# Gated latent cross-attention with rotary keys, then a ternary-weight feed-forward

A Trainium2 kernel in raw Bass, and a series of changes to it. Each change is traced through the code, then its result is given.

The kernel runs eight row tiles (`F` = 8) of four head-group steps each (`N` = 32), with one hand-ordered instruction queue per engine. The tensor engine projects, scores, transposes and multiplies into a few shared PSUM banks; the scalar engine takes exponentials, `Tanh`, `Gelu` and copies; the vector engine does maxima, moments, quantisation and residuals; the pool engine adds the rotary halves, normalises probabilities and takes roots. The feed-forward of a tile is spread over the following three tiles, so that most of its stages for the last three tiles fall into an `after` function on each of the four compute queues. Counting semaphores such as `z_done`, `h_moments` and `xq_ready` order the queues, and a wait on one of these names the count that the awaited tile, or half of it, brings. A flag read at run time chooses between a narrow body with one key tile and a wide body with two.

## The inputs

The reference program's inputs, by name, type and shape:

~~~text
x: float32 [4, 256, 256]
ctx_2048: float32 [4, 256, 256]
itok_BxS_0_1023: int32 [4, 256]
g_xattn: float32 [1]
g_ffn: float32 [1]
L0_xattn_W_kvc: float32 [256, 64]
L0_xattn_W_dq: float32 [256, 96]
L0_xattn_W_uq: float32 [96, 2048]
L0_xattn_W_qr: float32 [96, 1024]
L0_xattn_W_uk: float32 [64, 2048]
L0_xattn_W_kr: float32 [64, 64]
L0_xattn_W_uv: float32 [64, 2048]
L0_xattn_W_o: float32 [2048, 256]
L0_ffn_w1: float32 [1024, 256]
L0_ffn_b1: float32 [1024]
L0_ffn_ln_g: float32 [1024]
L0_ffn_ln_b: float32 [1024]
L0_ffn_w2: float32 [256, 1024]
L0_ffn_b2: float32 [256]
~~~

## The kernel

This version passes the check below. Parts that the changes do not touch are left out, as marked.

~~~python
from contextlib import ExitStack
import numpy as np
import concourse.bass as bass
from concourse import mybir
B, S, D = 4, 256, 256
H, HD, R = 16, 128, 64
KVC, QC = 64, 96
INNER = 1024
LOOKBACK = 8
P = 128
TILES = S // P
DC = D // P
IC = INNER // P
PAIRS = H // 2
GROUP = 4
STEPS = H // GROUP
F = B * TILES
N = F * STEPS
AHEAD = 2
SCALE = float(1.0 / np.sqrt(np.float32(HD + R)))
NEG = -1e30
EPS = 1e-5
MAGIC = 12582912.0
QMAX = 127.0
EYE, IOTA, COS, SIN, CONSTS = 0, P, P + S, P + 3 * S, P + 4 * S
# ... lines 26 to 38 left out
def build(nc, x, ctx_kv, itok, g_xattn, g_ffn, W_kvc, W_dq, W_uq, W_qr, W_uk, W_kr, W_uv, W_o,
          w1, b1, ln_g, ln_b, w2, b2, consts, out):
    fp32, bf16, i32 = mybir.dt.float32, mybir.dt.bfloat16, mybir.dt.int32
    ALU, ACT, AX = mybir.AluOpType, mybir.ActivationFunctionType, mybir.AxisListType
    KT = S // P
    with ExitStack() as stack:
        def sb(name, shape, dt=fp32):
            return stack.enter_context(nc.sbuf_tensor(name, shape, dt))
        def ps(name, shape, dt=fp32):
            return stack.enter_context(nc.psum_tensor(name, shape, dt))
        def sem(name):
            return stack.enter_context(nc.semaphore(name))
# ... lines 51 to 129 left out
        VAR, RSTD, SQ, MS, RRMS, AMAX, YMAX, FLOOR, QMUL = range(9)
# ... lines 131 to 133 left out
        def xs(i):
            return x_small[:, i:i + 1]
        def hs(i):
            return h_small[:, i:i + 1]
# ... lines 138 to 226 left out
        def behind(f, k, d):
            return (f, k - d) if k >= d else (f - 1, k - d + STEPS)
        def ahead(f, k):
            return (f, k + AHEAD) if k + AHEAD < STEPS else (f + 1, k + AHEAD - STEPS)
        def step_no(f, k):
            return f * STEPS + k
        def choose(eng, main):
            eng.wait_ge(wide_ready, 1)
            w = eng.value_load(wide[0:1, 0:1], min_val=0, max_val=1)
            with eng.If(w == 0):
                main(1)
            with eng.Else():
                main(KT)
        def run_tiles(body, after):
            for f in range(F):
                body(f)
            after()
        def slot(c):
            return 1 if c == F - 2 else 0
        def last_tile(c):
            return c == F - 1
        def down_bank(c):
            return bank_pair[:, 0:D] if last_tile(c) else bank_ff[:, 0, 0:D]
        def there(f, lag):
            return 0 <= f - lag < F
        def turn_lag(kts):
            return 2 if kts == 1 else 1
        def prob_of(n, kts):
            return prob_narrow[:, n % (2 * KT), :, :] if kts == 1 else prob_wide[:, n % 2, :, :]
        def prob_slots(kts):
            return 2 * KT if kts == 1 else 2
        def score_banks(k, kts):
            banks = bank_score[:, k % 2, :] if kts == 1 else bank_score[:, :, :].rearrange("p i s -> p (i s)")
            return banks.rearrange("p (h s) -> p h s", h=GROUP)
        groups = ((0, TILES), (TILES, 2 * TILES), (2 * TILES, F))
        def load_group(load, dst, src, i, name):
            lo, hi = groups[i]
            load(dst[:, lo:hi, :], src[:, lo:hi, :], f"{name}{i}")
        def input_banks(b):
            return bank_score if b % 2 == 0 else bank_ff
        def fold_bank(i):
            return bank_prob if i % 2 == 0 else bank_lat
        def square_dist(i):
            return z[:, i // (F // 2), i % (F // 2) * S:(i % (F // 2) + 1) * S]
# ... lines 271 to 273 left out
            def load(dst, src, name):
                sp.dma_start(dst, src).then_inc(in_sems[name], 16)
# ... lines 276 to 306 left out
        def _(pool):
            rope = R // 2
            pool.wait_ge(consts_made, 1)
            def input_root(b):
                lo, hi = b * TILES, (b + 1) * TILES
                pool.wait_ge(a_var_ready, b + 1)
                nc.gpsimd.tensor_tensor(a_root[:, lo:hi], a_var[:, lo:hi], half_neg[:, lo:hi], ALU.pow).then_inc(a_root_ready, 1)
# ... lines 314 to 323 left out
            def add_rope(even, odd, add_even, add_odd, s):
                pool.wait_ge(pair_turned, s + 1)
                nc.gpsimd.tensor_tensor(odd, odd, add_odd, ALU.add).then_inc(pair_half, 1)
                pool.wait_ge(pair_half, s + 1)
                nc.gpsimd.tensor_tensor(even, even, add_even, ALU.add).then_inc(pair_done, 1)
                pool.wait_ge(pair_done, s + 1)
            for b in range(B):
                add_rope(kcat[KVC:P, b, 0, :], kcat[0:R, b, 1, :], turned[KVC:P, b % 2, :], turned[0:R, b % 2, :], b)
            def add_rope_step(f, k):
                t = turned[:, k % 2, :].rearrange("p (j s) -> p j s", j=2)
                add_rope(qcat[KVC:P, k, :, 0, :], qcat[0:R, k, :, 1, :], t[KVC:P, :, :], t[0:R, :, :], B + step_no(f, k))
# ... lines 335 to 337 left out
            def link(ins):
                links["n"] += 1
                ins.then_inc(pool_link, 1)
                pool.wait_ge(pool_link, links["n"])
            def small(dst, a, b, op):
                return nc.gpsimd.tensor_tensor(dst, a, b, op)
            neg_half, pos_half, eps1 = half_neg[:, 0:1], half[:, 0:1], eps[:, 0:1]
            def floor_and_root(small_of, floor_ready):
                link(small(small_of(FLOOR), small_of(MS), pos_half, ALU.pow))
                nc.gpsimd.tensor_scalar(small_of(FLOOR), small_of(FLOOR), 1e-5 / QMAX, 1.0, ALU.mult, ALU.mult).then_inc(floor_ready, 1)
                link(small(small_of(RRMS), small_of(MS), neg_half, ALU.pow))
            def root_hq(c):
                pool.wait_ge(h_sumsq, c + 1)
                link(small(hs(MS), hs(SQ), eps1, ALU.add))
                floor_and_root(hs, h_floor)
            def root_x(c):
                pool.wait_ge(x_moments, c + 1)
                link(nc.gpsimd.tensor_scalar(xs(VAR), x_mv[:, 1:2], EPS, EPS, ALU.add, ALU.mult))
                link(small(xs(MS), xs(VAR), x_mv[:, 1:2], ALU.add))
                floor_and_root(xs, x_floor)
            def dequantise(small_of, layer, deq, scale_ready, count, deq_ready):
                pool.wait_ge(scale_ready, count)
                nc.gpsimd.tensor_scalar(deq, small_of(YMAX), small_of(RRMS), wmean[:, layer:layer + 1],
                                        ALU.mult, ALU.mult).then_inc(deq_ready, 1)
            def root_h(c):
                pool.wait_ge(h_moments, c + 1)
                link(small(hs(VAR), h_mv[:, 1:2], eps1, ALU.add))
                small(hs(RSTD), hs(VAR), neg_half, ALU.pow).then_inc(h_rstd, 1)
            def feed_forward(f, k):
                if k == 1 and there(f, 3):
                    root_hq(f - 3)
                    dequantise_h(f - 3)
                if k == 2 and there(f, 1):
                    root_x(f - 1)
                    dequantise_x(f - 1)
                if k == 3 and there(f, 2):
                    root_h(f - 2)
            def dequantise_x(c):
                dequantise(xs, 0, x_deq[:, 0:1], x_scale, c + 1, x_deq_ready)
            def dequantise_h(c):
                dequantise(hs, 1, h_deq[:, 0:1], h_scale, c + 1, h_deq_ready)
            def normalise(f, k, kts):
                n = step_no(f, k)
                pool.wait_ge(rsum_done, n + 1)
                p = prob_of(n, kts)
                nc.gpsimd.tensor_tensor(p, p, rsum[:, k % 2, :].unsqueeze(2).broadcast_to([P, GROUP, kts * P]),
                                        ALU.mult).then_inc(prob_scaled, 1)
            def body(f, kts):
                for k in range(STEPS):
                    if step_no(f, k) >= 1:
                        normalise(*behind(f, k, 1), kts)
                    if step_no(f, k) + AHEAD < N:
                        add_rope_step(*ahead(f, k))
                    feed_forward(f, k)
            def after(kts):
                normalise(F - 1, STEPS - 1, kts)
                root_x(F - 1)
                dequantise_x(F - 1)
                root_h(F - 2)
                root_hq(F - 3)
                dequantise_h(F - 3)
                root_h(F - 1)
                root_hq(F - 2)
                dequantise_h(F - 2)
                root_hq(F - 1)
                dequantise_h(F - 1)
            start = links["n"]
            def main(kts):
                links["n"] = start
                run_tiles(lambda f: body(f, kts), lambda: after(kts))
            choose(pool, main)
        @block.scalar
        def _(act):
            def load(dst, src, name):
                act.dma_start(dst, src).then_inc(in_sems[name], 16)
            ctx_v = ctx_kv.rearrange("b (t p) d -> p (b t) d", p=P)
            load_group(load, ctx_all, ctx_v, 0, "ctx")
# ... lines 415 to 417 left out
            def copy_x(b):
                act.wait_ge(xT_ready, b + 1)
                if b >= 2:
                    act.wait_ge(qc_ready, b - 1)
                nc.scalar.copy(xnT[:, b % 2, :, :], input_banks(b)[:, 0, :].rearrange("p (c s) -> p c s", c=DC)).then_inc(xT_copied, 1)
            def copy_latents(b):
                act.wait_ge(kvc_ready, b + 1)
                nc.scalar.copy(kcat[0:KVC, b, 0, :], bank_lat[0:KVC, 0:S])
                nc.scalar.copy(kcat[KVC:P, b, 1, :], bank_lat[KVC:P, 0:S]).then_inc(kvc_copied, 1)
                act.wait_ge(qc_ready, b + 1)
                nc.scalar.activation(qcT[:, b * S:(b + 1) * S], bank_prob[0:QC, 0:S], ACT.Copy,
                                     scale=SCALE).then_inc(qc_copied, 1)
            def copy_keys(b):
                act.wait_ge(kvk_ready, b + 1)
                nc.scalar.copy(kvc1[:, b * KT:(b + 1) * KT, 0:KVC],
                               bank_prob[:, S:S + KT * KVC].rearrange("p (t c) -> p t c", t=KT)).then_inc(kvk_copied, 1)
            def square_dists(b):
                for i in range(b * TILES, (b + 1) * TILES):
                    last = nc.scalar.activation(square_dist(i), iota, ACT.Square, bias=neg_seg[:, i:i + 1])
                last.then_inc(dist_ready, 1)
            act.wait_ge(consts_made, 1)
            nc.scalar.activation(tgate[:, 0:1], eps[:, 0:1], ACT.Exp)
            copy_x(0)
            copy_latents(0)
            for b in range(1, B):
                copy_x(b)
                copy_keys(b - 1)
                if b == 1:
                    act.wait_ge(seg_ready, 1)
                    act.wait_ge(in_sems["rope"], 16)
                square_dists(b - 1)
                copy_latents(b)
            copy_keys(B - 1)
            square_dists(B - 1)
            for i in range(H // 4):
                act.wait_ge(wt_ready, i + 1)
                if i >= 2:
                    act.wait_ge(fold_ready, i - 1)
                nc.scalar.copy(wuqT[:, i % 2, :, :], input_banks(i)[:, 0, 0:4 * QC].rearrange("p (h c) -> p h c", h=4))
                nc.scalar.copy(wukvT[:, 4 * i:4 * i + 4, :],
                               input_banks(i)[:, 1, :].rearrange("p (h c) -> p h c", h=4)).then_inc(wt_copied, 1)
            act.wait_ge(in_sems["gate0"], 16)
            act.wait_ge(in_sems["gate1"], 16)
            nc.scalar.activation(tgate[:, :], gates[:, :], ACT.Tanh).then_inc(gates_done, 1)
            def prepare(f, k):
                if f == 0 and k < 2:
                    name, src, room = (("w1", w1_sb, w1q), ("w2", w2_sb, w2q))[k]
                    act.wait_ge(in_sems[name], 16)
                    nc.scalar.activation(room[:, :], src[:, :, :].rearrange("p c n -> p (c n)"), ACT.Abs,
                                         accum_out=wabs[:, k:k + 1]).then_inc(wabs_ready, 1)
                if f == 1:
                    act.wait_ge(wqT_ready, k + 1)
                    src = bank_ff[:, 1, :].bitcast(bf16)
                    dst = w1T[:, k, :] if k < 2 else w2T[:, 4 * (k - 2):4 * (k - 1), :]
# ... lines 472 to 474 left out
            def copy_x1(c):
                act.wait_ge(xqT_ready, c + 1)
                nc.scalar.activation(xqT[:, :, :], bank_ff[:, 1, 0:D].rearrange("p (c s) -> p c s", c=DC),
                                     ACT.Copy, bias=-MAGIC).then_inc(xqT_copied, 1)
            def tanh(c):
                for i, part in enumerate(halves):
                    act.wait_ge(z_done, 2 * c + i + 1)
                    nc.scalar.activation(tanh_z[:, part], z[:, slot(c), part], ACT.Tanh, scale=0.5).then_inc(tanh_done, 1)
            def gelu(c, scale=0.5):
                for i, part in enumerate(halves):
                    act.wait_ge(silu_done, 2 * c + i + 1)
                    nc.scalar.activation(z[:, slot(c), part], z[:, slot(c), part], ACT.Gelu, scale=scale).then_inc(gelu_done, 1)
            def silu(c):
                for i, part in enumerate(halves):
                    act.wait_ge(z_done, 2 * c + i + 1)
                    nc.scalar.activation(z[:, slot(c), part], z[:, slot(c), part], ACT.Silu).then_inc(silu_done, 1)
            def sum_squares(c):
                act.wait_ge(h_ready, c + 1)
                nc.scalar.activation(junk[:, :], h[:, slot(c), :], ACT.Square, scale=float(INNER) ** -0.5,
                                     accum_out=hs(SQ)).then_inc(h_sumsq, 1)
            def copy_h(c, r):
                act.wait_ge(hqT_ready, 2 * c + r + 1)
                nc.scalar.activation(hqT[:, 4 * r:4 * r + 4, :], bank_ff[:, 1 - r, :].rearrange("p (c s) -> p c s", c=4),
                                     ACT.Copy, bias=-MAGIC).then_inc(hqT_copied, 1)
            def copy_latT(f, k):
                act.wait_ge(lat_ready, step_no(f, k) + 1)
                if f > 0:
                    act.wait_ge(attn_ready, f)
                nc.scalar.copy(latT[:, 2 * k:2 * k + 2, :],
                               bank_lat[:, 0:2 * P].rearrange("p (j s) -> p j s", j=2)).then_inc(latT_copied, 1)
            def copy_probT(f, k, kts):
                n = step_no(f, k)
                if n >= 2:
                    act.wait_ge(lat_ready, n - 1)
                for kt in range(kts):
                    act.wait_ge(probT_ready, n * kts + kt + 1)
                    nc.scalar.copy(probT[:, k % 2, kt, :, :],
                                   bank_prob[:, :].rearrange("p (h s) -> p h s", h=GROUP)).then_inc(probT_copied, 1)
            def exponentials(f, k, kts):
                n = step_no(f, k)
                src = score_banks(k, kts)
                act.wait_ge(max_done, n + 1)
                if n >= prob_slots(kts):
                    act.wait_ge(probT_ready, (n - prob_slots(kts) + 1) * kts)
                if n >= 2:
                    act.wait_ge(rsum_done, n - 1)
                for j in range(GROUP):
                    last = nc.scalar.activation(prob_of(n, kts)[:, j, :], src[:, j, :], ACT.Exp,
                                                bias=neg_max[:, k % 2, j:j + 1], accum_out=esum[:, k % 2, j:j + 1])
                last.then_inc(exp_done, 1)
            def main(kts):
                lag = turn_lag(kts)
                def body(f):
                    for k in range(STEPS):
# ... lines 529 to 533 left out
                            copy_x1(f - 2)
                        if k == 3 and there(f, 3):
                            copy_h(f - 3, 1)
                        if k == 1 and there(f, 3):
                            sum_squares(f - 3)
                        if f < F:
                            exponentials(f, k, kts)
                        prepare(f, k)
                        if k == 1 and there(f, 2):
                            tanh(f - 2)
                        if k == 2 and there(f, 3):
                            copy_h(f - 3, 0)
                        if k == 2 and there(f, 2):
                            gelu(f - 2)
                def after():
                    copy_latT(F - 1, STEPS - 1 - lag)
                    copy_x1(F - 2)
                    for k in range(STEPS - lag, STEPS):
                        copy_probT(F - 1, k, kts)
                        copy_latT(F - 1, k)
                    silu(F - 2)
                    gelu(F - 2, 1.0)
                    copy_x1(F - 1)
                    sum_squares(F - 3)
                    silu(F - 1)
                    gelu(F - 1, 1.0)
                    for r in range(2):
                        copy_h(F - 3, r)
                    sum_squares(F - 2)
                    for r in range(2):
                        copy_h(F - 2, r)
                    sum_squares(F - 1)
                    for r in range(2):
                        copy_h(F - 1, r)
                run_tiles(body, after)
            choose(act, main)
        @block.tensor
        def _(pe):
# ... lines 572 to 607 left out
            def keys(b):
                pe.wait_ge(kvc_copied, b + 1)
                if b:
                    pe.wait_ge(pair_turned, b)
                else:
                    pe.wait_ge(kweights, 2)
# ... lines 614 to 633 left out
            def transpose_weights(i):
                banks = input_banks(i)
                if i >= 2:
                    pe.wait_ge(wt_copied, i - 1)
                for j in range(4):
                    nc.tensor.transpose(banks[:, 0, j * QC:(j + 1) * QC], wuq[:, 4 * i + j, :], eye[0:QC, 0:QC])
                    last = nc.tensor.transpose(banks[:, 1, j * P:(j + 1) * P], wuk_wuv[:, 4 * i + j, :], eye)
                last.then_inc(wt_ready, 1)
            def fold(i):
                pe.wait_ge(wt_copied, i + 1)
                if i >= 2:
                    pe.wait_ge(fold_copied, i - 1)
                for j in range(4):
                    last = nc.tensor.matmul(fold_bank(i)[0:QC, j * KVC:(j + 1) * KVC], wuqT[:, i % 2, j, :], wukvT[:, 4 * i + j, 0:KVC],
                                            start=True, stop=True)
                last.then_inc(fold_ready, 1)
# ... lines 650 to 671 left out
            pe.wait_ge(far_ready, 1)
            nc.tensor.matmul(bank_ff[0:1, 0, 0:P], farthest[:, 0:1], eye, start=True, stop=True).then_inc(far_turned, 1)
            pe.wait_ge(fold_copied, 2)
            project(0, 1)
            pe.wait_ge(wide_ready, 1)
            pe.wait_ge(fold_copied, H // 4)
            def prepare_end(f, k):
                if f == 0:
                    if k == 1:
                        pe.wait_ge(in_sems["wo"], 16)
                        pe.wait_ge(wt_copied, H // 4)
                    if k in (1, 2):
                        for i in (2 * k - 2, 2 * k - 1):
                            if i >= 2:
                                pe.wait_ge(m_copied, i - 1)
                            for j in range(4):
                                hh = 4 * i + j
                                last = nc.tensor.matmul(bank_ff[(j % 2) * KVC:(j % 2 + 1) * KVC, i % 2, (j // 2) * D:(j // 2 + 1) * D],
                                                        wukvT[:, hh, KVC:P], wo[:, hh, :], start=True, stop=True)
                            last.then_inc(m_ready, 1)
                    if k == 2:
                        pe.wait_ge(wabs_ready, 2)
                        pe.wait_ge(m_copied, H // 4)
                        nc.tensor.matmul(bank_ff[:, 1, 0:2], ones[:, :], wabs[:, :], start=True, stop=True).then_inc(wtot_ready, 1)
            def transpose_ternary(f, k):
                if f == 1:
                    pe.wait_ge(wq_ready, 1 if k < 2 else 2)
                    if k:
                        pe.wait_ge(wqT_copied, k)
                    dst = bank_ff[:, 1, :].bitcast(bf16)
                    for j in range(8):
                        if k < 2:
                            src = w1q[:, j * D + k * P:j * D + (k + 1) * P]
                        else:
                            ic, dc = 4 * (k - 2) + j // 2, j % 2
                            src = w2q[:, dc * INNER + ic * P:dc * INNER + (ic + 1) * P]
                        last = nc.tensor.transpose(dst[:, j * P:(j + 1) * P], src, eye_b[:, :])
                    last.then_inc(wqT_ready, 1)
            def scores(f, k, kts):
                n = step_no(f, k)
                lag = 1 if kts == 1 else 0
                if n > lag:
                    pe.wait_ge(exp_done, n - lag)
                pe.wait_ge(pair_done, B + n + 1)
                per = GROUP // kts
# ... lines 717 to 728 left out
            def transpose_probs(f, k, kts):
                n = step_no(f, k)
                pe.wait_ge(prob_scaled, n + 1)
                for kt in range(kts):
                    if n * kts + kt > 0:
                        pe.wait_ge(probT_copied, n * kts + kt)
                    for j in range(GROUP):
                        last = nc.tensor.transpose(bank_prob[:, j * P:(j + 1) * P], prob_of(n, kts)[:, j, kt * P:(kt + 1) * P], eye)
                    last.then_inc(probT_ready, 1)
            def values(f, k, kts):
                n = step_no(f, k)
                b = f // TILES
                pe.wait_ge(probT_copied, (n + 1) * kts)
                if n > 0:
                    pe.wait_ge(latT_copied, n)
                for kt in range(kts):
                    for o in range(2):
                        last = nc.tensor.matmul(bank_lat[o * KVC:(o + 1) * KVC, 0:2 * P].rearrange("p (j s) -> p j s", j=2),
                                                kvc1[:, b * KT + kt, :], probT[:, k % 2, kt, o::2, :],
                                                start=(kt == 0), stop=(kt == kts - 1))
                last.then_inc(lat_ready, 1)
            def attn_out(c, steps=range(STEPS)):
                pe.wait_ge(latT_copied, c * STEPS + steps[-1] + 1)
                if c == 0:
                    pe.wait_ge(m_copied, H // 4)
                elif steps[0] == 0:
                    pe.wait_ge(z_done, 2 * c - 1)
                for j in range(2 * steps[0], 2 * steps[-1] + 2):
                    last = nc.tensor.matmul(bank_ff[:, 0, 0:D], latT[:, j, :], m_sb[:, j, :],
                                            start=(j == 0), stop=(j == PAIRS - 1))
                if steps[-1] == STEPS - 1:
                    last.then_inc(attn_ready, 1)
            def transpose_x(c):
                pe.wait_ge(xq_ready, c + 1)
                if c == 0:
                    pe.wait_ge(wqT_copied, 4)
                for j in range(DC):
                    last = nc.tensor.transpose(bank_ff[:, 1, j * P:(j + 1) * P], xl[:, j * P:(j + 1) * P], eye)
                last.then_inc(xqT_ready, 1)
            def up(c, waits=True):
                pe.wait_ge(xqT_copied, c + 1)
                if waits and c >= 2:
                    pe.wait_ge(y_done, c - 1)
                for half in range(2):
                    for j in range(DC):
                        last = nc.tensor.matmul(bank_ff[:, half, :], xqT[:, j, :], w1T[:, j, half * 512:(half + 1) * 512],
                                                start=(j == 0), stop=(j == DC - 1))
                last.then_inc(up_ready, 1)
            def transpose_h(c, r, freed, count):
                if r == 0:
                    pe.wait_ge(hq_ready, c + 1)
                pe.wait_ge(freed, count)
                for j in range(4):
                    last = nc.tensor.transpose(bank_ff[:, 1 - r, j * P:(j + 1) * P],
                                               h[:, slot(c), (4 * r + j) * P:(4 * r + j + 1) * P], eye)
                last.then_inc(hqT_ready, 1)
            def down(c):
                if not last_tile(c):
                    pe.wait_ge(hqT_copied, 2 * c + 2)
                for j in range(IC):
                    if last_tile(c) and j % 4 == 0:
                        pe.wait_ge(hqT_copied, 2 * c + 1 + j // 4)
                    last = nc.tensor.matmul(down_bank(c), hqT[:, j, :], w2T[:, j, :], start=(j == 0), stop=(j == IC - 1))
                last.then_inc(down_ready, 1)
            def feed_forward_mid(f, k, lag):
                if k == 2 and there(f, 1) and lag == 2:
                    attn_out(f - 1, range(STEPS - 1, STEPS))
                if k == 2 and there(f, 3):
                    transpose_h(f - 3, 0, z_done, 2 * (f - 1))
                if k == 3 and there(f, 3):
                    transpose_h(f - 3, 1, x1_done, f)
            def feed_forward_end(f, k, lag):
                if k == 0 and there(f, 2):
                    up(f - 2)
                if k == 1 and there(f, 1):
                    attn_out(f - 1, range(STEPS + 1 - lag))
                if k == 3 and there(f, 3):
                    down(f - 3)
            def main(kts):
# ... lines 808 to 816 left out
                            transpose_probs(*behind(f, k, lag), kts)
                        if n + AHEAD < N:
                            project(*ahead(f, k))
                        if k == 0 and there(f, 2):
                            transpose_x(f - 2)
                        feed_forward_mid(f, k, lag)
                        if n >= lag:
                            values(*behind(f, k, lag), kts)
                        feed_forward_end(f, k, lag)
                        prepare_end(f, k)
                        transpose_ternary(f, k)
                def after():
                    transpose_x(F - 2)
                    for k in range(STEPS - lag, STEPS):
                        transpose_probs(F - 1, k, kts)
                        if k == STEPS - 1:
                            up(F - 2)
                        values(F - 1, k, kts)
                    attn_out(F - 1, range(STEPS - 1))
                    attn_out(F - 1, range(STEPS - 1, STEPS))
                    pe.wait_ge(z_done, 2 * (F - 1))
                    transpose_x(F - 1)
                    pe.wait_ge(x1_done, F)
                    up(F - 1, waits=False)
                    transpose_h(F - 3, 0, z_done, 2 * F)
                    transpose_h(F - 3, 1, z_done, 2 * F)
                    down(F - 3)
                    transpose_h(F - 2, 0, hqT_copied, 2 * F - 4)
                    transpose_h(F - 2, 1, y_done, F - 2)
                    down(F - 2)
                    transpose_h(F - 1, 0, hqT_copied, 2 * F - 2)
                    transpose_h(F - 1, 1, y_done, F - 1)
                    down(F - 1)
                run_tiles(body, after)
            choose(pe, main)
        @block.vector
        def _(dve):
            links = {"n": 0}
            def link(ins):
                links["n"] += 1
                ins.then_inc(dve_link, 1)
                dve.wait_ge(dve_link, links["n"])
# ... lines 859 to 864 left out
            def input_moments(b):
# ... lines 866 to 872 left out
                link(last)
                nc.vector.tensor_scalar(a_var[:, lo:hi], a_mv[:, lo:hi, 1], EPS, None, ALU.add).then_inc(a_var_ready, 1)
            def input_norm(b):
                lo, hi = b * TILES, (b + 1) * TILES
                dve.wait_ge(a_root_ready, b + 1)
                for f in range(lo, hi):
                    last = nc.vector.tensor_scalar(xn[:, f, :], x_all[:, f, :], a_mv[:, f, 0:1], a_root[:, f:f + 1],
                                                   ALU.subtract, ALU.mult)
                last.then_inc(xn_ready, 1)
            def copy_ctx(b):
                dve.wait_ge(cT_ready, b + 1)
                if b >= 2:
                    dve.wait_ge(kvc_ready, b - 1)
                nc.vector.tensor_copy(ctxT[:, b % 2, :, :],
                                      input_banks(b)[:, 1, :].rearrange("p (c s) -> p c s", c=DC)).then_inc(cT_copied, 1)
            def turn_keys(b):
                dve.wait_ge(pair_ready, b + 1)
                nc.vector.tensor_tensor(kcat[KVC:P, b, 0, :], bank_pair[KVC:P, 0:S], cos_tab[KVC:P, 0, :], ALU.mult)
                nc.vector.tensor_tensor(kcat[0:R, b, 1, :], bank_pair[0:R, 0:S], cos_tab[0:R, 1, :], ALU.mult)
                if b >= 2:
                    dve.wait_ge(pair_done, b - 1)
                nc.vector.tensor_tensor(turned[:, b % 2, :], bank_swap[:, 0:S], sin_tab, ALU.mult).then_inc(pair_turned, 1)
            input_moments(0)
            input_norm(0)
# ... lines 897 to 902 left out
            link(nc.vector.tensor_copy(seg_f[:, :], seg_i[:, :]))
            nc.vector.tensor_scalar(neg_seg[:, :], seg_f[:, :], -1.0, None, ALU.mult).then_inc(seg_ready, 1)
            link(nc.vector.tensor_scalar(far[:, :], seg_f[:, :], mid, None, ALU.subtract))
            link(nc.vector.tensor_tensor(far[:, :], far[:, :], far[:, :], ALU.mult))
# ... lines 907 to 928 left out
            def copy_fold(i):
                dve.wait_ge(fold_ready, i + 1)
                src = fold_bank(i)[0:QC, 0:4 * KVC].rearrange("k (j e c) -> k j e c", e=2, c=KVC)
                nc.vector.tensor_copy(wcat[:, 2 * i:2 * i + 2, 0, 0:KVC], src[:, :, 0, :])
                nc.vector.tensor_copy(wcat[:, 2 * i:2 * i + 2, 1, R:P], src[:, :, 1, :]).then_inc(fold_copied, 1)
            def turn_step(f, k):
# ... lines 935 to 944 left out
                nc.vector.tensor_tensor(turned[:, k % 2, :].rearrange("p (j s) -> p j s", j=2),
                                        bank_swap[:, 0:S].rearrange("p (j s) -> p j s", j=2), sin, ALU.mult).then_inc(pair_turned, 1)
            copy_fold(0)
            copy_fold(1)
# ... lines 949 to 955 left out
            def prepare(f, k):
                if f == 0 and k in (1, 2):
                    for i in (2 * k - 2, 2 * k - 1):
                        dve.wait_ge(m_ready, i + 1)
                        nc.vector.tensor_copy(m_sb[:, 2 * i:2 * i + 2, :],
                                              bank_ff[:, i % 2, :].rearrange("p (j n) -> p j n", j=2)).then_inc(m_copied, 1)
                if f == 0 and k == 2:
                    dve.wait_ge(wtot_ready, 1)
                    link(nc.vector.tensor_scalar(wmean[:, :], bank_ff[:, 1, 0:2], 1.0 / (INNER * D), 1e-5, ALU.mult, ALU.max))
                    link(nc.vector.reciprocal(winv[:, :], wmean[:, :]))
                for i, part in {(0, 2): ((0, 0),), (0, 3): ((0, 1), (0, 2)), (1, 0): ((1, 0),),
                                (1, 1): ((1, 1), (1, 2))}.get((f, k), ()):
                    ternary(i, part)
            def ternary(i, part):
                src, dst = ((w1_sb, w1q), (w2_sb, w2q))[i]
                src = src[:, :, :].rearrange("p c n -> p (c n)")
                if part == 0:
                    link(nc.vector.tensor_scalar(src, src, winv[:, i:i + 1], 1.0, ALU.mult, ALU.min))
                elif part == 1:
                    link(nc.vector.tensor_scalar(src, src, -1.0, MAGIC, ALU.max, ALU.add))
                else:
                    nc.vector.tensor_scalar(dst[:, :], src, MAGIC, None, ALU.subtract).then_inc(wq_ready, 1)
            def absmax(src, small):
                links["n"] += 1
                nc.vector.tensor_reduce(small(AMAX), src, AX.X, ALU.max, apply_absolute_value=True).then_inc(dve_link, 1)
                return links["n"]
            def quantise(src, small, amax, floor, scale, count, ready):
                dve.wait_ge(floor, count)
                dve.wait_ge(dve_link, amax)
                nc.vector.tensor_scalar(small(YMAX), small(AMAX), 1.0 / QMAX, small(FLOOR), ALU.mult, ALU.max).then_inc(scale, 1)
                dve.wait_ge(scale, count)
                link(nc.vector.reciprocal(small(QMUL), small(YMAX)))
                nc.vector.tensor_scalar(src, src, small(QMUL), MAGIC, ALU.mult, ALU.add).then_inc(ready, 1)
            def take_wait(i=0):
                nc.vector.memset(pad[:, i:i + 1], 0.0)
            def first_product(c):
                if c == 0:
                    dve.wait_ge(in_sems["b1"], 16)
                dve.wait_ge(x_deq_ready, c + 1)
                dve.wait_ge(up_ready, c + 1)
                for i, part in enumerate(halves):
                    nc.vector.scalar_tensor_tensor(z[:, slot(c), part], bank_ff[:, i, :], x_deq[:, 0:1], b1_bc[:, part],
                                                   ALU.mult, ALU.add).then_inc(z_done, 1)
            def silu(c):
                for i, part in enumerate(halves):
                    dve.wait_ge(tanh_done, 2 * c + i + 1)
                    nc.vector.scalar_tensor_tensor(z[:, slot(c), part], tanh_z[:, part], 1.0, z[:, slot(c), part],
                                                   ALU.add, ALU.mult).then_inc(silu_done, 1)
            def moments_h(c):
                for i, part in enumerate(halves):
                    dve.wait_ge(gelu_done, 2 * c + i + 1)
                    take_wait(i)
                    last = nc.vector.bn_stats(h_stats[:, 6 * i:6 * i + 6], z[:, slot(c), part])
                link(last)
                take_wait()
                nc.vector.bn_aggr(h_mv[:, :], h_stats[:, :]).then_inc(h_moments, 1)
            def layer_norm_h(c):
                dst = h[:, slot(c), :]
                if c == 0:
                    dve.wait_ge(in_sems["g"], 16)
                    dve.wait_ge(in_sems["lb"], 16)
                dve.wait_ge(h_rstd, c + 1)
                link(nc.vector.scalar_tensor_tensor(dst, z[:, slot(c), :], h_mv[:, 0:1], g_bc[:, :], ALU.subtract, ALU.mult))
                nc.vector.scalar_tensor_tensor(dst, dst, hs(RSTD), lb_bc[:, :], ALU.mult, ALU.add).then_inc(h_ready, 1)
            def quantise_h(c, between=None):
                dve.wait_ge(h_ready, c + 1)
                amax = absmax(h[:, slot(c), :], hs)
                if between:
                    between()
                quantise(h[:, slot(c), :], hs, amax, h_floor, h_scale, c + 1, hq_ready)
            def residual_and_quantise(c):
                x1 = x_all[:, c, :]
                dve.wait_ge(attn_ready, c + 1)
                nc.vector.scalar_tensor_tensor(x1, bank_ff[:, 0, 0:D], tgate[:, 0:1], x1, ALU.mult, ALU.add).then_inc(x1_done, 1)
                dve.wait_ge(x1_done, c + 1)
                take_wait()
                link(nc.vector.bn_stats(x_stats[:, :], x1))
                take_wait()
                nc.vector.bn_aggr(x_mv[:, :], x_stats[:, :]).then_inc(x_moments, 1)
                dve.wait_ge(x_moments, c + 1)
                link(nc.vector.tensor_scalar(xl[:, :], x1, x_mv[:, 0:1], None, ALU.subtract))
                quantise(xl[:, :], xs, absmax(xl[:, :], xs), x_floor, x_scale, c + 1, xq_ready)
            def output(c):
                if c == 0:
                    dve.wait_ge(in_sems["b2"], 16)
                dve.wait_ge(h_deq_ready, c + 1)
                dve.wait_ge(down_ready, c + 1)
                link(nc.vector.scalar_tensor_tensor(ytmp[:, :], down_bank(c), h_deq[:, 0:1], b2_bc[:, :],
                                                    ALU.mult, ALU.add))
                if c > 0:
                    dve.wait_ge(out_stored, 16 * c)
                nc.vector.scalar_tensor_tensor(y[:, :], ytmp[:, :], tgate[:, 1:2], x_all[:, c, :],
                                               ALU.mult, ALU.add).then_inc(y_done, 1)
            def feed_forward(f, k):
                if k == 0 and there(f, 3):
                    layer_norm_h(f - 3)
                if k == 1 and there(f, 3):
                    quantise_h(f - 3, lambda: silu(f - 2))
                elif k == 1 and there(f, 2):
                    silu(f - 2)
                if k == 2 and there(f, 1):
                    residual_and_quantise(f - 1)
                if k == 3:
                    stages = [(moments_h, 2), (output, 3)]
                    if f == F - 1:
                        stages.reverse()
                    for stage, lag in stages:
                        if there(f, lag):
                            stage(f - lag)
            def softmax_max(f, k, kts):
                n = step_no(f, k)
                dve.wait_ge(score_ready, n + 1)
                if n >= 2:
                    dve.wait_ge(exp_done, n - 1)
                nc.vector.tensor_reduce(neg_max[:, k % 2, :], score_banks(k, kts), AX.X, ALU.max,
                                        negate=True).then_inc(max_done, 1)
            def invert_sums(f, k):
                n = step_no(f, k)
                dve.wait_ge(exp_done, n + 1)
                if n >= 2:
                    dve.wait_ge(prob_scaled, n - 1)
                nc.vector.reciprocal(rsum[:, k % 2, :], esum[:, k % 2, :]).then_inc(rsum_done, 1)
            dve.wait_ge(gates_done, 1)
            so_far = links["n"]
            def main(kts):
                links["n"] = so_far
                def body(f):
                    for k in range(STEPS):
                        n = step_no(f, k)
                        if k == 1 and there(f, 2):
                            first_product(f - 2)
                        softmax_max(f, k, kts)
                        if n >= 1:
                            invert_sums(*behind(f, k, 1))
                        if n + AHEAD < N:
                            turn_step(*ahead(f, k))
                        prepare(f, k)
                        feed_forward(f, k)
                def after():
                    invert_sums(F - 1, STEPS - 1)
                    first_product(F - 2)
                    layer_norm_h(F - 3)
                    residual_and_quantise(F - 1)
                    moments_h(F - 2)
                    quantise_h(F - 3, lambda: first_product(F - 1))
                    layer_norm_h(F - 2)
                    quantise_h(F - 2, lambda: (moments_h(F - 1), output(F - 3)))
                    layer_norm_h(F - 1)
                    quantise_h(F - 1, lambda: output(F - 2))
                    output(F - 1)
                run_tiles(body, after)
            choose(dve, main)
_INS = ['x', 'ctx_2048', 'itok_BxS_0_1023', 'g_xattn', 'g_ffn', 'L0_xattn_W_kvc', 'L0_xattn_W_dq',
        'L0_xattn_W_uq', 'L0_xattn_W_qr', 'L0_xattn_W_uk', 'L0_xattn_W_kr', 'L0_xattn_W_uv', 'L0_xattn_W_o',
        'L0_ffn_w1', 'L0_ffn_b1', 'L0_ffn_ln_g', 'L0_ffn_ln_b', 'L0_ffn_w2', 'L0_ffn_b2']
def kernel(**inputs):
    import numpy as _np
# ... lines 1113 to 1117 left out
    for name in _INS:
        a = _np.ascontiguousarray(inputs[name])
        arrays[f"in_{name}"] = a
        args.append(nc.dram_tensor(f"in_{name}", a.shape, _mybir.dt.from_np(a.dtype), kind="ExternalInput").ap())
    c = shape_constants()
    arrays["in_consts"] = c
    args.append(nc.dram_tensor("in_consts", c.shape, _mybir.dt.from_np(c.dtype), kind="ExternalInput").ap())
    args.append(nc.dram_tensor("out_x", (B, S, D), _mybir.dt.float32, kind="ExternalOutput").ap())
# ... lines 1126 to 1129 left out
~~~

## The check

Each version is built for the chip and then run in the instruction-level simulator with its race detector on. The run must end, and the outputs must be finite and agree with the reference within bounds. A version can fail by a data race (a PSUM bank conflict among them), a semaphore race, a deadlock, NaN or inf, wrong values, a read of memory that it has not written, or a refusal by the build. The simulator fills memory that was never written with NaN and refuses most reads of bytes that still belong to an earlier tile.

## Change 1, to the kernel above

~~~diff
--- before.py
+++ after.py
@@ -370,8 +370,6 @@
                 if k == 2 and there(f, 1):
                     root_x(f - 1)
                     dequantise_x(f - 1)
-                if k == 3 and there(f, 2):
-                    root_h(f - 2)
             def dequantise_x(c):
                 dequantise(xs, 0, x_deq[:, 0:1], x_scale, c + 1, x_deq_ready)
             def dequantise_h(c):
@@ -386,6 +384,8 @@
                 for k in range(STEPS):
                     if step_no(f, k) >= 1:
                         normalise(*behind(f, k, 1), kts)
+                    if k == 0 and there(f, 3):
+                        root_h(f - 3)
                     if step_no(f, k) + AHEAD < N:
                         add_rope_step(*ahead(f, k))
                     feed_forward(f, k)
~~~

The change moves the in-loop `root_h` call from step 3 of tile `f`, for tile `f - 2`, to step 0, for tile `f - 3`, ahead of `add_rope_step`. Two things are to be checked: whether `hs(VAR)` and `hs(RSTD)` are written only when no earlier tile still needs them, and whether the loop and `after` together raise `h_rstd` to the count each `layer_norm_h` awaits.

`root_h(c)` starts with `pool.wait_ge(h_moments, c + 1)`, then writes `hs(VAR)` and `hs(RSTD)`. Only the next pool instruction, behind a `link`, reads `hs(VAR)`. `layer_norm_h(c - 1)` reads the previous `hs(RSTD)` at step 0 of tile `c + 2`; `quantise_h(c - 1)` waits for its `h_ready` at step 1, and `moments_h(c)` comes at step 3. No needed value is overwritten.

The moved call runs for `f` = 3 to 7, which is tiles 0 to 4, so the loop leaves `h_rstd` at 5. `after` calls `root_h` only for `F - 2` and `F - 1`, so tile 5 has no `root_h`.

On the vector queue `layer_norm_h(F - 3)` awaits 6 and stands ahead of `residual_and_quantise(F - 1)`. On the pool queue `root_x(F - 1)` awaits `x_moments` of 8 with 7 raised, and the eighth belongs to that same `residual_and_quantise(F - 1)`. The next `h_rstd` increment, in `root_h(F - 2)`, stands behind `root_x(F - 1)`. The circle is closed: `transpose_x(F - 1)` never gets `xq_ready` of 8, nor `copy_x1(F - 1)` its `xqT_ready` of 8. The kernel deadlocks.

Verdict: it deadlocks.

Result: the version deadlocked.

~~~text
DeadlockException: Deadlock detected!
simulate(): machine quiescent with 35 timeline(s) still parked — deadlock:
  core 0 I-1592: parked on SemWait { wait: SyncWait { sync_type: semaphore, id: 181, ant_name: Some("xqT_ready"), wait_mode: sem_ge_imm, wait_value: Some(8), wait_reg: None }, receive_overhead_ns: 8 }
  core 0 I-1594: parked on DeviceAcquire { device: Engine { engine: Activation, component: WAIT_STAGE }, role: OTHER, parts: DeviceParts { mask: 65535, mode: 0 } }
  core 0 I-1596: parked on DeviceAcquire { device: Engine { engine: Activation, component: WAIT_STAGE }, role: OTHER, parts: DeviceParts { mask: 65535, mode: 0 } }
  core 0 I-1598: parked on DeviceAcquire { device: Engine { engine: Activation, component: WAIT_STAGE }, role: OTHER, parts: DeviceParts { mask: 65535, mode: 0 } }
[cut]
~~~

## Change 2, to the kernel above

~~~diff
--- before.py
+++ after.py
@@ -247,6 +247,8 @@
             return c == F - 1
         def down_bank(c):
             return bank_pair[:, 0:D] if last_tile(c) else bank_ff[:, 0, 0:D]
+        def attn_bank(c):
+            return bank_swap[:, 0:D] if last_tile(c) else bank_ff[:, 0, 0:D]
         def there(f, lag):
             return 0 <= f - lag < F
         def turn_lag(kts):
@@ -370,7 +372,7 @@
                 if k == 2 and there(f, 1):
                     root_x(f - 1)
                     dequantise_x(f - 1)
-                if k == 3 and there(f, 2):
+                if k == 3 and there(f, 2) and f < F - 1:
                     root_h(f - 2)
             def dequantise_x(c):
                 dequantise(xs, 0, x_deq[:, 0:1], x_scale, c + 1, x_deq_ready)
@@ -392,6 +394,7 @@
             def after(kts):
                 normalise(F - 1, STEPS - 1, kts)
                 root_x(F - 1)
+                root_h(F - 3)
                 dequantise_x(F - 1)
                 root_h(F - 2)
                 root_hq(F - 3)
@@ -543,7 +546,7 @@
                             tanh(f - 2)
                         if k == 2 and there(f, 3):
                             copy_h(f - 3, 0)
-                        if k == 2 and there(f, 2):
+                        if k == 2 and there(f, 2) and f < F - 1:
                             gelu(f - 2)
                 def after():
                     copy_latT(F - 1, STEPS - 1 - lag)
@@ -551,12 +554,13 @@
                     for k in range(STEPS - lag, STEPS):
                         copy_probT(F - 1, k, kts)
                         copy_latT(F - 1, k)
-                    silu(F - 2)
-                    gelu(F - 2, 1.0)
+                    gelu(F - 3)
+                    tanh(F - 2)
                     copy_x1(F - 1)
+                    gelu(F - 2)
                     sum_squares(F - 3)
-                    silu(F - 1)
-                    gelu(F - 1, 1.0)
+                    tanh(F - 1)
+                    gelu(F - 1)
                     for r in range(2):
                         copy_h(F - 3, r)
                     sum_squares(F - 2)
@@ -751,10 +755,12 @@
                 pe.wait_ge(latT_copied, c * STEPS + steps[-1] + 1)
                 if c == 0:
                     pe.wait_ge(m_copied, H // 4)
+                elif last_tile(c):
+                    pe.wait_ge(pair_turned, B + N)
                 elif steps[0] == 0:
                     pe.wait_ge(z_done, 2 * c - 1)
                 for j in range(2 * steps[0], 2 * steps[-1] + 2):
-                    last = nc.tensor.matmul(bank_ff[:, 0, 0:D], latT[:, j, :], m_sb[:, j, :],
+                    last = nc.tensor.matmul(attn_bank(c), latT[:, j, :], m_sb[:, j, :],
                                             start=(j == 0), stop=(j == PAIRS - 1))
                 if steps[-1] == STEPS - 1:
                     last.then_inc(attn_ready, 1)
@@ -826,17 +832,18 @@
                         prepare_end(f, k)
                         transpose_ternary(f, k)
                 def after():
+                    attn_out(F - 1, range(STEPS - lag))
                     transpose_x(F - 2)
                     for k in range(STEPS - lag, STEPS):
-                        transpose_probs(F - 1, k, kts)
                         if k == STEPS - 1:
                             up(F - 2)
+                        transpose_probs(F - 1, k, kts)
+                        if k > STEPS - lag:
+                            attn_out(F - 1, range(k - 1, k))
                         values(F - 1, k, kts)
-                    attn_out(F - 1, range(STEPS - 1))
                     attn_out(F - 1, range(STEPS - 1, STEPS))
                     pe.wait_ge(z_done, 2 * (F - 1))
                     transpose_x(F - 1)
-                    pe.wait_ge(x1_done, F)
                     up(F - 1, waits=False)
                     transpose_h(F - 3, 0, z_done, 2 * F)
                     transpose_h(F - 3, 1, z_done, 2 * F)
@@ -1023,10 +1030,13 @@
                 if between:
                     between()
                 quantise(h[:, slot(c), :], hs, amax, h_floor, h_scale, c + 1, hq_ready)
-            def residual_and_quantise(c):
+            x_amax = {}
+            def quantise_x(c):
+                quantise(xl[:, :], xs, x_amax[c], x_floor, x_scale, c + 1, xq_ready)
+            def residual(c):
                 x1 = x_all[:, c, :]
                 dve.wait_ge(attn_ready, c + 1)
-                nc.vector.scalar_tensor_tensor(x1, bank_ff[:, 0, 0:D], tgate[:, 0:1], x1, ALU.mult, ALU.add).then_inc(x1_done, 1)
+                nc.vector.scalar_tensor_tensor(x1, attn_bank(c), tgate[:, 0:1], x1, ALU.mult, ALU.add).then_inc(x1_done, 1)
                 dve.wait_ge(x1_done, c + 1)
                 take_wait()
                 link(nc.vector.bn_stats(x_stats[:, :], x1))
@@ -1034,7 +1044,7 @@
                 nc.vector.bn_aggr(x_mv[:, :], x_stats[:, :]).then_inc(x_moments, 1)
                 dve.wait_ge(x_moments, c + 1)
                 link(nc.vector.tensor_scalar(xl[:, :], x1, x_mv[:, 0:1], None, ALU.subtract))
-                quantise(xl[:, :], xs, absmax(xl[:, :], xs), x_floor, x_scale, c + 1, xq_ready)
+                x_amax[c] = absmax(xl[:, :], xs)
             def output(c):
                 if c == 0:
                     dve.wait_ge(in_sems["b2"], 16)
@@ -1054,14 +1064,13 @@
                 elif k == 1 and there(f, 2):
                     silu(f - 2)
                 if k == 2 and there(f, 1):
-                    residual_and_quantise(f - 1)
+                    residual(f - 1)
+                    quantise_x(f - 1)
                 if k == 3:
-                    stages = [(moments_h, 2), (output, 3)]
-                    if f == F - 1:
-                        stages.reverse()
-                    for stage, lag in stages:
-                        if there(f, lag):
-                            stage(f - lag)
+                    if there(f, 2) and f < F - 1:
+                        moments_h(f - 2)
+                    if there(f, 3):
+                        output(f - 3)
             def softmax_max(f, k, kts):
                 n = step_no(f, k)
                 dve.wait_ge(score_ready, n + 1)
@@ -1094,10 +1103,15 @@
                 def after():
                     invert_sums(F - 1, STEPS - 1)
                     first_product(F - 2)
+                    residual(F - 1)
+                    moments_h(F - 3)
+                    quantise_x(F - 1)
+                    silu(F - 2)
                     layer_norm_h(F - 3)
-                    residual_and_quantise(F - 1)
+                    first_product(F - 1)
                     moments_h(F - 2)
-                    quantise_h(F - 3, lambda: first_product(F - 1))
+                    silu(F - 1)
+                    quantise_h(F - 3)
                     layer_norm_h(F - 2)
                     quantise_h(F - 2, lambda: (moments_h(F - 1), output(F - 3)))
                     layer_norm_h(F - 1)
~~~

The change puts the last tile's attention output in `bank_swap`, swaps the tail's `ACT.Silu` for tanh and `silu`, and reorders all four `after` queues. Two things are to be checked: whether `bank_swap` and `bank_ff` are each overwritten only after their last readers finish, and whether the reordered waits on `h_moments`, `gelu_done`, `x_floor` and `xqT_copied` can all be met without a cycle.

The `bank_swap` reads in `turn_keys` and `turn_step` raise `pair_turned`; the rope addition of step 31 waits for 4 + 32 = 36, and `attn_out(F - 1)` waits for the same `B + N`. Its pieces cover pairs 0 to 7 once, with `start` only at pair 0. In `bank_ff`, `up(F - 2)` awaits `y_done` of 5, raised by `output(4)` behind `residual(6)`. `transpose_x(F - 1)` follows `z_done` of 14, both reads of `first_product(F - 2)`. `up(F - 1)` awaits `xqT_copied` of 8, and `transpose_h(F - 3, 0, ...)` awaits `z_done` of 16. Each last reader is finished.

`residual(F - 1)` raises `x_moments` to 8, so `root_x(F - 1)` gives `x_floor` 8. `gelu(F - 3)` needs `silu_done` of 12, all from the loop, so `moments_h(F - 3)` completes and `root_h(F - 3)` gets `h_moments` 6. `quantise_x(F - 1)` then frees `transpose_x(F - 1)`, `copy_x1(F - 1)` and `up(F - 1)`. `tanh(F - 2)`, `silu(F - 2)` and `gelu(F - 2)` start from `z_done` 14 and bring `gelu_done` 14. `moments_h(F - 2)` thus precedes `quantise_h(F - 3)`, as `root_h(F - 2)` precedes `root_hq(F - 3)`. For the last tile, `tanh(F - 1)` follows `sum_squares(F - 3)`, whose `h_ready` of 6 comes from `layer_norm_h(F - 3)`, ahead of `silu(F - 1)` on the vector queue; `gelu(F - 1)` then brings `gelu_done` 16 for the `moments_h(F - 1)` inside `quantise_h(F - 2, ...)`. No cycle exists.

Verdict: it passes the check.

Result: the version passed the check.

## Change 3, on top of change 2

~~~diff
--- before.py
+++ after.py
@@ -399,8 +399,8 @@
                 root_h(F - 2)
                 root_hq(F - 3)
                 dequantise_h(F - 3)
+                root_hq(F - 2)
                 root_h(F - 1)
-                root_hq(F - 2)
                 dequantise_h(F - 2)
                 root_hq(F - 1)
                 dequantise_h(F - 1)
@@ -487,10 +487,6 @@
                 for i, part in enumerate(halves):
                     act.wait_ge(silu_done, 2 * c + i + 1)
                     nc.scalar.activation(z[:, slot(c), part], z[:, slot(c), part], ACT.Gelu, scale=scale).then_inc(gelu_done, 1)
-            def silu(c):
-                for i, part in enumerate(halves):
-                    act.wait_ge(z_done, 2 * c + i + 1)
-                    nc.scalar.activation(z[:, slot(c), part], z[:, slot(c), part], ACT.Silu).then_inc(silu_done, 1)
             def sum_squares(c):
                 act.wait_ge(h_ready, c + 1)
                 nc.scalar.activation(junk[:, :], h[:, slot(c), :], ACT.Square, scale=float(INNER) ** -0.5,
~~~

The change runs `root_hq(F - 2)` before `root_h(F - 1)` in the pool engine's `after` and deletes the scalar block's `silu` function. Two things are to be checked: whether `h_sumsq` can reach `F - 1` before the pool engine has raised `h_rstd` for the last tile, and whether every remaining increment of `silu_done` that `gelu` awaits comes from the vector block's `silu`.

`root_hq(F - 2)` awaits `h_sumsq` of 7, which `sum_squares(F - 2)` raises once `h_ready` is 7. That comes from `layer_norm_h(F - 2)`, which awaits `h_rstd` of 7, raised by `root_h(F - 2)` earlier on the pool queue. Ahead of `sum_squares(F - 2)` the scalar queue needs `silu_done` 16 and the tile-5 transposes, and neither uses `h_rstd` of 8.

`root_h(F - 1)` then awaits `h_moments` of 8. `moments_h(F - 1)` runs inside `quantise_h(F - 2, ...)` before its wait on `h_floor`, and the waits ahead of it on the vector queue, such as `h_floor` of 6 and `h_rstd` of 7, are met by pool work that stands ahead of `root_hq(F - 2)`. `root_h` writes only `hs(VAR)` and `hs(RSTD)`, so `dequantise_h(F - 2)` still finds its `hs(RRMS)`. `layer_norm_h(F - 2)` has read `hs(RSTD)`, because `quantise_h` first waits for its `h_ready`.

In the version it starts from, the scalar `after` calls `tanh` where it once called `silu`. The vector `silu` runs for tiles 0 to 5 in `feed_forward` and for 6 and 7 in `after`, with two increments each: 16 in all. The last `gelu` awaits 2 * 7 + 2 = 16, so every count is supplied.

Verdict: it passes the check.

Result: the version passed the check.

## Change 4, to the kernel above

~~~diff
--- before.py
+++ after.py
@@ -836,7 +836,6 @@
                     attn_out(F - 1, range(STEPS - 1, STEPS))
                     pe.wait_ge(z_done, 2 * (F - 1))
                     transpose_x(F - 1)
-                    pe.wait_ge(x1_done, F)
                     up(F - 1, waits=False)
                     transpose_h(F - 3, 0, z_done, 2 * F)
                     transpose_h(F - 3, 1, z_done, 2 * F)
~~~

The change removes the tensor engine's wait for `x1_done` to reach `F` between `transpose_x(F - 1)` and `up(F - 1, waits=False)`. Two things are to be checked: whether `first_product(F - 2)` has read both halves of `bank_ff` before they are overwritten, and whether the waits on `xq_ready` and `xqT_copied` order `residual_and_quantise(F - 1)`'s read of `bank_ff[:, 0, 0:D]` before `up(F - 1)` writes there.

`first_product` raises `z_done` once for each half it has read from `bank_ff`. Tiles 0 to 5 in the loop bring it to 12, and `first_product(F - 2)` brings it to 14. The line `pe.wait_ge(z_done, 2 * (F - 1))` waits for 14 and still stands ahead of `transpose_x(F - 1)` and `up(F - 1, waits=False)`, so both halves have been read.

`residual_and_quantise(F - 1)` reads `bank_ff[:, 0, 0:D]` in the instruction that raises `x1_done` to 8. The vector queue then executes `dve.wait_ge(x1_done, c + 1)` before it computes moments, `xl` and the quantised value, whose last instruction raises `xq_ready` to 8.

`transpose_x(F - 1)` awaits that 8 and writes only `bank_ff[:, 1, ...]`. `copy_x1(F - 1)` awaits its `xqT_ready` and raises `xqT_copied` to 8, and `up(F - 1)` awaits 8 there even with `waits=False`. The chain from `x1_done` through `xq_ready` and `xqT_ready` to `xqT_copied` thus places the residual's read before the write. It also covers the scalar read of `bank_ff[:, 1, 0:D]`. The deleted wait carried no ordering of its own.

Verdict: it passes the check.

Result: the version passed the check.
